# A change to a kernel

A Trainium2 kernel in raw Bass. Each change is traced through the code before it is run; then its result is given, and at the end why.

## The inputs

The reference program's inputs, by name, type and shape:

~~~text
x: float32 [384, 1024]
src: int32 [6528]
dst: int32 [6528]
edge_type_5: int32 [6528]
L0_gnn_edge_type_weights: float32 [4]
L0_gnn_wq: float32 [1024, 1024]
L0_gnn_bq: float32 [1024]
L0_gnn_wk: float32 [1024, 1024]
L0_gnn_bk: float32 [1024]
L0_gnn_wv: float32 [1024, 1024]
L0_gnn_bv: float32 [1024]
L0_gnn_wiq: float32 [1024, 1024]
L0_gnn_biq: float32 [1024]
L0_gnn_wik: float32 [1024, 1024]
L0_gnn_bik: float32 [1024]
L0_gnn_wiv: float32 [1024, 1024]
L0_gnn_biv: float32 [1024]
L0_gnn_wo: float32 [1024, 1024]
L0_gnn_bo: float32 [1024]
L0_ffn_clip_x: float32 [1]
L0_ffn_clip_down: float32 [1]
L0_ffn_w_gate: float32 [352, 1024]
L0_ffn_w_up: float32 [352, 1024]
L0_ffn_w_down: float32 [1024, 352]
~~~

## The kernel

This version passes the check below. Parts that the changes do not touch are left out, as marked.

~~~python
from contextlib import ExitStack
import concourse.bass as bass
from concourse import mybir
F32 = mybir.dt.float32
F32R = mybir.dt.float32r
BF16 = mybir.dt.bfloat16
F16 = mybir.dt.float16
I32 = mybir.dt.int32
I8 = mybir.dt.int8
ALU = mybir.AluOpType
ACT = mybir.ActivationFunctionType
X_AXIS = mybir.AxisListType.X
AXES = (X_AXIS, mybir.AxisListType.XY)
P = 128
N = 384
NT = N // P
C = 1024
KT = C // P
D = 64
HC = C // 2
E = 6528
EC = 56
GROUPS = 13
LISTS = 3
PER_LIST = E // P // LISTS
I_F = 352
I_TILES = [(0, P), (P, P), (2 * P, I_F - 2 * P)]
IT = len(I_TILES)
RING = 4
STAGE = 4
PIECES = [slice(q * C // 4, (q + 1) * C // 4) for q in range(4)]
CV, CIV, CQ, CK, CPAIR, CO = 0, 8, 16, 24, 32, 48
CHUNKS = 56
BACK = 31
AHEAD = 2
TURNED_BACK = (4, 5, 6, 7)
MAGIC = 1.5 * 2.0 ** 23
HALF = 1536.0
HALF_BITS = 0x6600
NO_EDGE = -1e30
LEAST_WEIGHT = 1e-30
QMAX = 127.0
LN_EPS = 1e-5
ROOT_C = 32.0
SCALE = 1.0 / D ** 0.5
BIAS_V, BIAS_Q, BIAS_K, BIAS_IQ, BIAS_IK, BIAS_IV = (KT * i for i in range(6))
def gnn_ffn(nc, x, weights, biases, bias_o, edge_cols, edge_rows, edge_w, clips,
            w_gate_up, w_down, codes, out):
    with ExitStack() as ctx:
        def sb(name, shape, dt):
            return ctx.enter_context(nc.sbuf_tensor(name, shape, dt))
        def sem(name):
            return ctx.enter_context(nc.semaphore(name))
        X = sb("X", [P, NT, C], F32)
        XT = [sb(f"XT{i}", [P, KT, N], F32R) for i in range(2)]
        AT = [sb(f"AT{i}", [P, KT, N], F32R) for i in range(2)]
        QT = [sb(f"QT{i}", [P, KT, N], F32R) for i in range(2)]
        V2 = sb("V2", [P, NT, C], F32)
        stage = sb("stage", [P, STAGE, C], F32)
        ring = [sb(f"ring{i}", [P, RING, C], F32R) for i in range(2)]
        scratch = sb("scratch", [P, 3 * NT * N], F32)
        PT = [[sb(f"PT{h}{i}", [P, NT, N], F32R) for i in range(2)] for h in range(2)]
        Q2 = [[sb(f"Q2{b}{i}", [P, N], F32R) for i in range(2)] for b in range(2)]
        K2 = [sb(f"K2{i}", [P, N], F32R) for i in range(2)]
        ROWS = [slice(h * D, h * D + D) for h in range(2)]
        VA = [sb(f"VA{h}", [P, NT, P], F32R) for h in range(2)]
        guT = sb("guT", [P, KT, 2 * I_F], BF16)
        wdN = sb("wdN", [P, KT, I_F], BF16)
        ident = sb("ident", [P, P], F32)
        wide = sb("wide", [P, 5 * P], BF16)
        tri = sb("tri", [P, P], BF16)
        place = sb("place", [P, EC], I32)
        last_stats = sb("last_stats", [P, 3, 6], F32)
        bounds = sb("bounds", [P, 4], F32)
        bias = sb("bias", [P, 6 * KT], F32)
        edges = sb("edges", [P, 3, EC], I32)
        erow = sb("erow", [2 * EC, P], I32)
        rows = sb("rows", [2 * EC, P], F16)
        sel = sb("sel", [2 * EC, EC], F16)
        later = sb("later", [P, 8, P], BF16)
        turner = sb("turner", [P, P], F16)
        minus = sb("minus", [P, 1], F32)
        eps = sb("eps", [P, 1], F32)
        unclip = sb("unclip", [P, 1], F32)
        scaled_inv = sb("scaled_inv", [P, NT], F32)
        fsc = sb("fsc", [P, 3, 2 * 4, 2], F32)
        ecol = sb("ecol", [P, 8, EC], F32)
        dup = sb("dup", [P, EC], F32)
        diag = sb("diag", [P, P], F32)
        ew = sb("ew", [P, 8, 4], F32)
        clip = sb("clip", [P, 4, 2], F32)
        stats = sb("stats", [P, NT, 2, 6], F32)
        mv = sb("mv", [P, NT, 2], F32)
        rs = sb("rs", [P, 7, NT], F32)
        sums = sb("sums", [P, 3], F32)
# ... lines 96 to 101 left out
        PS = ctx.enter_context(nc.psum_tensor("PS", [P, 8, HC], F32))
        PROJ, TPOSE, OUT = 0, 2, 1
        def score_bank(p, h, m):
            return 2 + h * NT + m if p < 7 else 2 + (2 * m + h) % 4
        def turn_bank(p, h, m):
            return 2 + h * NT + m if p < 7 else 2 + (h * NT + m) % 4
        INNER_V = ((7, 6, 5), (0, 1, 4))
        KEYS = 4
# ... lines 110 to 113 left out
        FFN_BUF = (2, 0, 1, 2, 0, 1, 0, 1)
        FFN_LANDED = (32, 32, 32, 48, 64, 64, 96, 80)
        SM = [scratch[:, h * NT * N:(h + 1) * NT * N].rearrange("p (t n) -> p t n", t=NT) for h in range(2)]
        mask = scratch[:, 2 * NT * N:3 * NT * N].rearrange("p (t n) -> p t n", t=NT)
        bo_bc = scratch[:, C + I_F:2 * C + I_F]
        at = KT * N // 2
# ... lines 120 to 130 left out
        row_part = [V2[:, m, 0:HC] for m in range(NT)]
        blank = scratch[:, 3 * C:3 * C + N].rearrange("p (a n) -> p a n", a=1)
        tables = [scratch[:, 0:NT * N], scratch[:, NT * N:2 * NT * N],
                  PT[0][0][:, :, :].rearrange("p t n -> p (t n)").bitcast(F32)]
        mask_flat = scratch[:, 2 * NT * N:3 * NT * N]
        gu_ps = PS[:, 2, :].bitcast(F16).rearrange("p (k i) -> p k i", k=KT)
        DN_BANK = (6, 2, 0)
        wdT = stage[:, 2:4, :].rearrange("p s c -> p (s c)").bitcast(BF16)[:, 0:IT * C].rearrange("p (i c) -> p i c", i=IT)
        def dn_ps(i):
            return PS[:, DN_BANK[i], :].bitcast(BF16)
        WO, GATE, UP, DOWN, RED = ((0, 6), (7, 4), (5, (2, 4))), (2, 5, 1), (0, 7, 3), ((6, 2, 3, 4), (0, 5, 1, 7)), (5, 4)
        DIRECT, SPREAD = (5, 1, 7), 2
        ROW_PIECES = (slice(0, HC // 2), slice(HC // 2, HC))
        TURNED = ((1, 0, 7), (3, 6, 4))
        V_BANK = (7, 6, 0, 1, 0, 1, 0, 1)
        FIRST = (4, 5, 6, 0, 1, 2, 3, 7)
        def x_turned(k):
            return PS[:, k, 0:N].rearrange("p (m n) -> p m n", m=NT) if k < 7 else PS[:, 4:4 + NT, N:HC]
        xt_tile = [[XT[i][:, k, :].rearrange("p (m n) -> p m n", m=NT) for k in range(KT)] for i in range(2)]
        def wo_chunk(c):
            if c < RING:
                return [ring[i][:, c, :] for i in range(2)]
            area, at_c = (QT, (c - RING) * C) if c < 7 else (AT, 0)
            return [area[i][:, :, :].rearrange("p k n -> p (k n)")[:, at_c:at_c + C] for i in range(2)]
        def turned(hf, m):
            return PS[:, TURNED[hf][m], :].rearrange("p (k n) -> p k n", k=4)
        stage_in = [sem(f"stage_in{i}") for i in range(STAGE)]
        w_high = sem("w_high")
        w_low = sem("w_low")
        w_used = sem("w_used")
        x_in = [sem(f"x_in{i}") for i in range(NT)]
        edges_in = sem("edges_in")
        small_in = sem("small_in")
        bc_in = sem("bc_in")
        bo_added = sem("bo_added")
        consts = sem("consts")
        dve_chain = sem("dve_chain")
        act_chain = sem("act_chain")
        sums_in = sem("sums_in")
        var_ready = sem("var_ready")
        root_ready = sem("root_ready")
        y_ready = sem("y_ready")
        t_full = sem("t_full")
        t_high = sem("t_high")
        t_low = sem("t_low")
        proj_high = sem("proj_high")
        proj_low = sem("proj_low")
        acc_free = sem("acc_free")
        rows_ready = sem("rows_ready")
        cols_ready = sem("cols_ready")
        blank_ready = sem("blank_ready")
        kind_ready = sem("kind_ready")
        codes_blank = [sem(f"codes_blank{b}") for b in range(LISTS)]
        place_ready = sem("place_ready")
        scattered = [sem(f"scattered{b}") for b in range(LISTS)]
        code_back = [sem(f"code_back{b}") for b in range(LISTS)]
        pool_chain = sem("pool_chain")
        key_full = sem("key_full")
        key_used = sem("key_used")
        ffn_in = [sem(f"ffn_in{i}") for i in range(3)]
        iv_full = sem("iv_full")
# ... lines 192 to 240 left out
        class Chain:
            def __init__(self, eng, s):
                self.eng, self.sem, self.n = eng, s, 0
            def link(self, ins):
                ins.then_inc(self.sem, 1)
                self.n = self.n + 1
            def join(self):
                self.eng.wait_ge(self.sem, self.n)
            def step(self, ins):
                self.link(ins)
                self.join()
        block = ctx.enter_context(nc.Block())
        @block.sync
        def _(sp):
            def load(c, slot):
                sp.dma_start(stage[:, slot, :], weights[bass.ds(c, 1), :, :].rearrange("c p n -> p (c n)")
                             ).then_inc(stage_in[slot], 16)
            def load_ffn(s, taken):
                if taken:
                    sp.wait_ge(ffn_evac, taken)
                i, j = s // 4, s % 4
                buf = FFN_BUF[s]
                if j < IT:
                    sp.dma_start(gu_in[buf], w_gate_up[IT * i + j:IT * i + j + 1, :, :].rearrange(
                        "s p (b n) -> p (s b) n", b=2)).then_inc(ffn_in[buf], 16)
                sp.dma_start(dn_in[buf], w_down[s:s + 1, :, :].rearrange("s p n -> p (s n)")
                             ).then_inc(ffn_in[buf], 16)
            for t in range(NT):
                sp.dma_start(X[:, t, :], x[t * P:(t + 1) * P, :]).then_inc(x_in[t], 16)
            for c in range(STAGE):
                load(c, c)
            sp.wait_ge(blank_ready, 1)
            for b in range(LISTS):
                sp.dma_start(codes[b].rearrange("(m p n) -> p m n", m=NT, p=P), blank.to_broadcast([P, NT, N])
                             ).then_inc(codes_blank[b], 16)
            def chunks(first, last):
                with sp.Fori(first // STAGE, last // STAGE) as i:
                    for j in range(STAGE):
                        sp.wait_ge(w_low, STAGE * i + (j - STAGE + 1))
                        load(STAGE * i + j, j)
            def next_chunk(c):
                sp.wait_ge(w_low, c - STAGE + 1)
                load(c, c % STAGE)
# ... lines 284 to 311 left out
        def _(pool):
# ... lines 313 to 332 left out
            pool.affine_select(out=turner[:, :], in_=turner[:, :], compare_op=ALU.not_equal, fill=1.0,
                               base=0, pattern=[[-1, P]], channel_multiplier=1).then_inc(consts, 1)
            pool.memset(blank, 0.0).then_inc(blank_ready, 1)
            chain = Chain(pool, pool_chain)
            chain.step(pool.affine_select(out=sel[:, :], in_=sel[:, :], compare_op=ALU.not_equal, fill=float(N),
                                          base=0, pattern=[[-1, EC]], channel_multiplier=1))
            pool.affine_select(out=sel[:, :], in_=sel[:, :], compare_op=ALU.not_equal, fill=1.0,
                               base=-EC, pattern=[[-1, EC]], channel_multiplier=1).then_inc(rows_ready, 1)
            SRC, DST, KEY, TYP, NEG, VAL, SPARE = range(7)
# ... lines 342 to 344 left out
            chain.link(pool.tensor_copy(ecol[:, DST, :], edges[:, 1, :]))
            chain.step(pool.tensor_scalar(ecol[:, TYP, :], edges[:, 2, :], 4.0, -1.0, ALU.min, ALU.add))
            chain.link(pool.tensor_scalar(ecol[:, KEY, :], ecol[:, SRC, :], float(N), None, ALU.mult))
            chain.step(pool.tensor_scalar(ecol[:, NEG, :], ecol[:, TYP, :], 0.0, 4.0, ALU.is_lt, ALU.mult))
            chain.link(pool.tensor_tensor(ecol[:, KEY, :], ecol[:, KEY, :], ecol[:, DST, :], ALU.add))
            chain.step(pool.tensor_tensor(ecol[:, TYP, :], ecol[:, TYP, :], ecol[:, NEG, :], ALU.add))
            pool.sem_inc(cols_ready, 1)
            def edge_values():
                parts = (VAL, NEG, SPARE, SPARE + 1)
                pool.wait_ge(kind_ready, 1)
                for w, to in enumerate(parts):
                    chain.link(pool.tensor_scalar(ecol[:, to, :], ecol[:, TYP, :], float(w), ew[:, 5, w:w + 1],
                                                  ALU.is_equal, ALU.mult))
                chain.join()
                chain.link(pool.tensor_tensor(ecol[:, VAL, :], ecol[:, VAL, :], ecol[:, NEG, :], ALU.add))
                chain.step(pool.tensor_tensor(ecol[:, SPARE, :], ecol[:, SPARE, :], ecol[:, SPARE + 1, :], ALU.add))
                chain.step(pool.tensor_tensor(ecol[:, VAL, :], ecol[:, VAL, :], ecol[:, SPARE, :], ALU.add))
            def low(c, slot):
                pool.wait_ge(w_high, c + 1)
                for piece in PIECES:
                    ins = pool.tensor_tensor(ring[1][:, slot, piece], stage[:, slot % STAGE, piece],
                                             ring[0][:, slot, piece].bitcast(F32), ALU.subtract)
                ins.then_inc(w_low, 1)
            pool.wait_ge(y_ready, NT + 1)
            for c in range(CIV + 1):
                low(c, c % RING)
            edge_values()
            low(CIV + 1, (CIV + 1) % RING)
            pool.wait_ge(place_ready, 1)
            for i in range(PER_LIST):
                for b in range(LISTS):
                    t = b * PER_LIST + i
                    if i:
                        pool.wait_ge(scattered[b], 16 * i)
                    else:
                        pool.wait_ge(codes_blank[b], 16)
                    pool.indirect_dma_start(codes[b].rearrange("(n a) -> n a", a=1),
                                            bass.IndirectOffsetOnAxis(ap=place[:, t:t + 1], axis=0),
                                            ecol[:, VAL, t:t + 1], None, bounds_check=N * N - 1, oob_is_err=False
# ... lines 384 to 394 left out
            def spare_low(c):
                pool.wait_ge(w_high, c + 1)
                high, low_part = wo_chunk(c - CO)
                pool.tensor_tensor(low_part, stage[:, c % STAGE, :], high.bitcast(F32), ALU.subtract).then_inc(w_low, 1)
            def pair_v(u):
                for h, r in enumerate(ROWS):
                    if u:
                        pool.wait_ge(o_full, 2 * u + h - 1)
                    pool.tensor_copy(VA[h][:, :, r], V2[:, :, u * P + h * D:u * P + h * D + D]).then_inc(vp_high, 1)
                    pool.wait_ge(vp_high, 2 * u + h + 1)
                    pool.sem_inc(vp_seen, 1)
                    pool.tensor_tensor(VA[h][:, :, ROWS[1 - h]], V2[:, :, u * P + h * D:u * P + h * D + D],
                                       VA[h][:, :, r].bitcast(F32), ALU.subtract).then_inc(vp_low, 1)
            pair_v(0)
            for c in range(CPAIR + 4, 40):
# ... lines 410 to 421 left out
            for m in range(NT):
                pool.wait_ge(row_scaled, m + 1)
                for cs in ROW_PIECES:
                    pool.tensor_tensor(X[:, m, cs], row_part[m][:, cs], X[:, m, cs], ALU.add).then_inc(row_out, 1)
        @block.scalar
        def _(act):
            chain = Chain(act, act_chain)
            act.dma_start(edges[:, :, :], edge_cols).then_inc(edges_in, 16)
            act.dma_start(erow[:, :], edge_rows).then_inc(edges_in, 16)
            act.dma_start(bias[:, :], biases).then_inc(small_in, 16)
            act.dma_start(ew[:, 0, :], edge_w.rearrange("(a n) -> a n", a=1).to_broadcast([P, 4])
                          ).then_inc(small_in, 16)
# ... lines 434 to 437 left out
            def high(c2, c, slot):
                act.wait_ge(stage_in[slot % STAGE], 16 * (c2 + 1))
                act.wait_ge(w_used, c + 1)
                act.activation(ring[0][:, slot, :], stage[:, slot % STAGE, :], ACT.Copy).then_inc(w_high, 1)
            def spare_high(c):
                act.wait_ge(stage_in[c % STAGE], 16 * (c // STAGE + 1))
                act.wait_ge(w_used, RING + (CO if c == CHUNKS - 1 else CO - 1))
                act.activation(wo_chunk(c - CO)[0], stage[:, c % STAGE, :], ACT.Copy).then_inc(w_high, 1)
            def t_take(tau, bank, dst):
                act.wait_ge(t_full, tau + 1)
                act.activation(dst, PS[:, bank, 0:N], ACT.Copy).then_inc(t_high, 1)
            def root(var, m):
                act.activation(rs[:, 1, m:m + 1], var, ACT.Sqrt, scale=0.25, bias=eps[:, 0:1]).then_inc(root_ready, 1)
            act.wait_ge(var_ready, 1)
            root(mv[:, 0, 1:2], 0)
# ... lines 453 to 469 left out
            def early(dst, chunk0, bias0):
                with act.Fori(0, 2) as i:
                    for j in range(4):
                        high(i + ((chunk0 + AHEAD + j) // STAGE), 4 * i + (chunk0 + AHEAD + j), (j + AHEAD) % RING)
                        act.wait_ge(w_used, 4 * i + (RING + chunk0 + j + 1))
                        act.activation(dst[0][:, bass.ds(4 * i + j, 1), :].rearrange("p k n -> p (k n)"),
                                       PS[:, PROJ + j % 2, 0:N], ACT.Identity,
                                       bias=bias[:, bass.ds(4 * i + (bias0 + j), 1)]).then_inc(proj_high, 1)
            act.wait_ge(small_in, 3 * 16)
            def ffn_take(s):
                i, j = s // 4, s % 4
                act.wait_ge(ffn_q, s + 1)
                act.activation(wdN[:, s, :], dn_half[FFN_BUF[s]], ACT.Identity, bias=minus[:, 0:1]).then_inc(down_packed, 1)
                if j < IT:
                    i0, iw = I_TILES[j]
                    act.wait_ge(ffn_full, IT * i + j + 1)
                    act.activation(guT[:, :, I_F * i + i0:I_F * i + i0 + iw], gu_ps[:, :, 0:iw], ACT.Identity,
                                   bias=minus[:, 0:1]).then_inc(ffn_evac, 1)
            for s in range(8):
                high((s + AHEAD) // STAGE, s + AHEAD, (s + AHEAD) % RING)
                if s == 1:
                    chain.step(act.activation(ew[:, 1, :], ew[:, 0, :], ACT.Abs))
                    chain.step(act.activation(ew[:, 2, :], ew[:, 1, :], ACT.Exp, scale=-1.0))
                elif s == 2:
                    act.activation(ew[:, 3, :], ew[:, 2, :], ACT.Ln, bias=1.0).then_inc(soft_in, 1)
                elif s == 3:
                    act.activation(clip[:, 1, :], clip[:, 0, :], ACT.Exp, scale=-1.0).then_inc(soft_in, 1)
                elif s == 7:
                    ffn_take(0)
                act.wait_ge(w_used, RING + s + 1)
                act.activation(AT[0][:, s, :], PS[:, V_BANK[s], 0:N], ACT.Identity,
                               bias=bias[:, BIAS_V + s:BIAS_V + s + 1]).then_inc(proj_high, 1)
            for s in range(8):
                high((s + CIV + AHEAD) // STAGE, s + CIV + AHEAD, (s + AHEAD) % RING)
# ... lines 504 to 508 left out
                    for m in range(NT):
                        if m < NT - 1:
                            act.wait_ge(iv_full, 2 * (s // 4) + m + 1)
                        else:
                            act.wait_ge(w_used, RING + CIV + s + 1)
                        act.activation(V2[:, m, s // 4 * HC:(s // 4 + 1) * HC], PS[:, INNER_V[s // 4][m], :], ACT.Copy
                                       ).then_inc(acc_free, 1)
            early(QT, CQ, BIAS_Q)
            early(AT, CK, BIAS_K)
            def q_high(t):
                act.wait_ge(w_used, 2 * t + (RING + CPAIR + 1))
                act.activation(Q2[t % 2][0][:, :], PS[:, PROJ, 0:N], ACT.Identity,
                               bias=bias[:, BIAS_IQ + t:BIAS_IQ + t + 1]).then_inc(proj_high, 1)
            def k_high(t):
                act.wait_ge(w_used, 2 * t + (RING + CPAIR + 2))
                act.activation(K2[0][:, :], PS[:, PROJ + (t < 2), 0:N], ACT.Identity,
                               bias=bias[:, BIAS_IK + t:BIAS_IK + t + 1]).then_inc(proj_high, 1)
            def exps(p, h):
                act.wait_ge(greatest_in, 2 * p + h + 1)
                for m in range(NT):
                    ins = act.activation(SM[h][:, m, :], SM[h][:, m, :], ACT.Exp, scale=-1.0,
                                         bias=smx[:, 0, h * NT + m:h * NT + m + 1],
                                         accum_out=smx[:, 2, h * NT + m:h * NT + m + 1])
                ins.then_inc(exp_done, 1)
            def o_take(u, h):
                r = slice(h * D, h * D + D)
                act.wait_ge(o_full, 2 * u + h + 1)
                act.activation(XT[0][r, u, :], PS[r, OUT, 0:N], ACT.Identity,
                               bias=bias[r, BIAS_IV + u:BIAS_IV + u + 1]).then_inc(o_high, 1)
            def probs_high(u, h):
                for m in range(NT):
                    t_take(6 * u + (KT + h * NT + m), turn_bank(u, h, m), PT[h][0][:, m, :])
            def pair_high(c):
                high(c // STAGE, c, c % RING)
# ... lines 543 to 591 left out
            for m in range(NT):
# ... lines 593 to 597 left out
                if m < NT - 1:
                    act.wait_ge(mean_ready, m + 1)
                    act.activation(V2[:, m, :], X[:, m, :], ACT.Identity, bias=nmean[:, m:m + 1]).then_inc(centred, 1)
                    act.wait_ge(centred, m + 1)
                    act.wait_ge(inv_ready, m + 1)
# ... lines 603 to 619 left out
            def down_take(i):
                iw = I_TILES[i][1]
                act.wait_ge(down_full, i + 1)
                act.activation(wdT[0:iw, i, :], dn_ps(i)[0:iw, :], ACT.Copy).then_inc(down_ready, 1)
# ... lines 624 to 639 left out
        def _(pe):
            pe.sem_inc(w_used, RING)
            pe.wait_ge(consts, 11)
            def keep_clock(n, columns=slice(0, N), bank=0):
                for _ in range(n):
                    pe.matmul(PS[:, bank, columns], wide[:, 0:P], wide[:, 0:columns.stop - columns.start],
                              start=True, stop=True)
# ... lines 647 to 658 left out
            def passes(outs, lhs, rhs, start, stop):
                for n, (a, b) in enumerate(((0, 0), (0, 1), (1, 0))):
                    ins = pe.matmul(outs, lhs[a], rhs[b], start=start and n == 0, stop=stop and n == 2,
                                    skip_group_check=True)
                return ins
            def begin(c, a):
                pe.wait_ge(w_low, c + 1)
                if a is not None:
                    pe.wait_ge(proj_low, a + 1)
            def part(slot, bank, src, ks):
                w = [ring[i][:, slot, :].rearrange("p (k o) -> p k o", k=KT) for i in range(2)]
                for k in ks:
                    ins = passes(PS[:, PROJ + bank, 0:N], [w[i][:, k, :] for i in range(2)],
                                 [src[i][:, k, :] for i in range(2)], k == 0, k == KT - 1)
                return ins
            def finish(ins):
                ins.then_inc(w_used, 1)
            def project(c, a, slot, src):
                begin(c, a)
                finish(part(slot, slot % 2, src, range(KT)))
            def ffn_turn(s):
                if s % 4 == IT:
                    return
                n = IT * (s // 4) + s % 4
                pe.wait_ge(ffn_q, s + 1)
                if n:
                    pe.wait_ge(ffn_evac, n)
                buf, iw = FFN_BUF[s], I_TILES[s % 4][1]
                for k in range(KT):
                    ins = pe.transpose(gu_ps[:, k, 0:iw], gu_half[buf][0:iw, k // 4, k % 4 * P:(k % 4 + 1) * P],
                                       turner[0:iw, 0:iw])
                ins.then_inc(ffn_full, 1)
            def keys(g):
                if g > 1:
                    pe.wait_ge(key_used, g - 1)
                for n in range(4):
                    e = 4 * g + n
                    ins = pe.matmul(PS[:, KEYS + g % 2, n * P:(n + 1) * P],
                                    sel[:, e:e + 1].to_broadcast([2 * EC, P]), rows[:, :], start=True, stop=True,
                                    skip_group_check=True)
                ins.then_inc(key_full, 1)
# ... lines 700 to 703 left out
                def rest(n):
                    k = FIRST[n]
                    if s == 0:
                        pe.wait_ge(t_low, 2 + n + 1)
                    pe.matmul(outs, w[0][:, k, :], XT[1][:, k, :], start=False, stop=False, skip_group_check=True)
                def low_weight(n):
                    k = FIRST[n]
                    return pe.matmul(outs, w[1][:, k, :], XT[0][:, k, :], start=False, stop=n == KT - 1,
                                     skip_group_check=True)
# ... lines 713 to 740 left out
            for c in range(8):
                i, j = c // 4, c % 4
                pe.wait_ge(w_low, CIV + c + 1)
                if i == 0:
                    pe.wait_ge(proj_low, 2 * j + 4)
                w = [ring[s][:, c % RING, :].rearrange("p (k o) -> p k o", k=2) for s in range(2)]
                for m in range(NT):
                    if c == 0 and m == 2:
                        pe.wait_ge(key_used, 13)
                    if c == 4 and m == 0:
                        pe.wait_ge(proj_low, 8 + 2)
                    for k2 in range(2):
                        k = 2 * j + k2
# ... lines 754 to 756 left out
                        ins.then_inc(iv_full, 1)
                finish(ins)
                if c < 6:
                    ffn_turn(c + 2)
            pe.wait_ge(acc_free, NT + 1)
            project(CQ, 8, 0, XT)
            pe.wait_ge(acc_free, 2 * NT)
            for c in range(CQ + 1, CK):
                project(c, c - CQ + 8, c % RING, XT)
            with pe.Fori(0, 2) as i:
                for j in range(4):
                    project(4 * i + (CK + j), 4 * i + (16 + j), j, XT)
            def score(p, tiles):
                for m in tiles:
                    for n, (a, b) in enumerate(((0, 0), (0, 1), (1, 0))):
                        for h, r in enumerate(ROWS):
                            ins = pe.matmul(PS[:, score_bank(p, h, m), 0:N], Q2[p % 2][a][r, m * P:(m + 1) * P],
                                            K2[b][r, :], start=n == 0, stop=n == 2)
                            if n == 2:
                                ins.then_inc(s_full[h], 1)
            def turn_probs(u, h):
                pe.wait_ge(p_ready, 2 * u + h + 1)
                for m in range(NT):
                    if u == 7 and (h, m) > (1, 0):
                        pe.wait_ge(t_low, 2 + KT + 6 * u + m)
                    for n in range(NT):
                        ins = pe.transpose(PS[:, turn_bank(u, h, m), n * P:(n + 1) * P],
                                           SM[h][:, n, m * P:(m + 1) * P], ident[:, :])
                    ins.then_inc(t_full, 1)
            def weigh(u, h):
                pe.wait_ge(vp_low, 2 * u + h + 1)
                if u or h:
                    pe.wait_ge(o_low, 2 * u + h)
                pe.wait_ge(t_low, 2 + KT + 6 * u + NT * (h + 1))
                for m in range(NT):
                    for s in range(2):
                        ins = pe.matmul(PS[:, OUT, 0:N], VA[h][:, m, :], PT[h][s][:, m, :],
                                        start=(m, s) == (0, 0), stop=(m, s) == (NT - 1, 1))
                ins.then_inc(o_full, 1)
            def pair_part(c, ks, bank=0):
                return part(c % RING, bank, QT if c % 2 == 0 else AT, ks)
            def pair_project(c, bank=0):
                finish(pair_part(c, range(KT), bank))
            project(32, 24, 0, QT)
            project(33, 25, 1, AT)
            begin(34, 26)
            pair_part(34, range(0, 6))
            pe.wait_ge(proj_low, 2 + 26)
            score(0, range(NT))
            finish(pair_part(34, range(6, 8)))
            begin(35, 27)
            pair_project(35, 1)
            turn_probs(0, 0)
            turn_probs(0, 1)
            begin(36, 28)
            pair_project(36)
            pe.wait_ge(proj_low, 2 + 28)
            weigh(0, 0)
            for u in range(5):
                pe.wait_ge(proj_low, 2 + 2 * u + 28)
                pe.wait_ge(t_low, 2 + KT + 6 * u + 6)
                score(u + 1, range(NT))
                begin(37 + 2 * u, 2 * u + 30)
# ... lines 820 to 826 left out
            def output(m, hf, js):
                for j in js:
                    w = [chunk[:, :].rearrange("p (k o) -> p k o", k=2) for chunk in wo_chunk(4 * hf + j)]
                    if m == 0 or (m, hf) == (1, 0):
                        pe.wait_ge(w_low, CO + 4 * hf + j + 1)
                        pe.wait_ge(o_low, 4 * (j + 1))
                    for k2 in range(2):
                        k = 2 * j + k2
                        ins = passes(PS[:, WO[m][hf], :], [XT[i][:, k, m * P:(m + 1) * P] for i in range(2)],
                                     [w[i][:, k2, :] for i in range(2)], k == 0, k == KT - 1)
                    if j == 3:
                        ins.then_inc(wo_full, 1)
            pe.wait_ge(proj_low, 2 + 38)
            pe.wait_ge(t_low, 2 + KT + 6 * 6)
            score(6, range(NT))
# ... lines 842 to 845 left out
            turn_probs(6, 1)
            pe.wait_ge(proj_low, 2 + 40)
            output(0, 0, (0, 1))
            weigh(6, 0)
# ... lines 850 to 870 left out
            def output_last(g):
                if g:
                    pe.wait_ge(x_added, 4)
                cs = slice(g * HC // 2, (g + 1) * HC // 2)
                for j in range(4):
                    w = [chunk[:, :].rearrange("p (k o) -> p k o", k=2) for chunk in wo_chunk(4 + j)]
                    for k2 in range(2):
                        k = 2 * j + k2
                        ins = passes(PS[:, WO[2][1][g], cs], [XT[i][:, k, 2 * P:3 * P] for i in range(2)],
                                     [w[i][:, k2, cs] for i in range(2)], k == 0, k == KT - 1)
                ins.then_inc(wo_full, 1)
            def turn_y(m, hf):
                pe.wait_ge(y_scaled, m + 1 if m < NT - 1 else NT + hf)
                for k in range(4):
                    kc = 4 * hf + k
                    ins = pe.transpose(turned(hf, m)[:, k, :], V2[:, m, kc * P:(kc + 1) * P], ident[:, :])
                ins.then_inc(yt_full, 1)
            def spread_max(n, at_col, turns):
                pe.wait_ge(red_t, turns)
                pe.transpose(PS[:, RED[n], 0:P], gmx[:, at_col:at_col + 1].to_broadcast([P, P]), ident[:, :]
                             ).then_inc(red_b, 1)
# ... lines 892 to 909 left out
            def gate_up(g, i, ks, ms=slice(0, N)):
                i0, iw = I_TILES[i]
                for k in ks:
                    ins = pe.matmul(PS[0:iw, (GATE, UP)[g][i], ms], guT[:, k, g * I_F + i0:g * I_F + i0 + iw],
                                    xqT[:, k, ms], start=(k == 0 and ms.start == 0), stop=(k == KT - 1 and ms.stop == N),
                                    skip_group_check=True)
                return ins
# ... lines 917 to 957 left out
            def down_in(i):
                pe.wait_ge(down_ready, max(i + 1, 2))
                pe.wait_ge(hq_ready, i + 1)
            def direct(m, i):
                iw = I_TILES[i][1]
                ins = pe.matmul(PS[:, DIRECT[m], :], hq[0:iw, i, m * P:(m + 1) * P], wdT[0:iw, i, 0:HC],
                                start=(i == 0), stop=(i == IT - 1), skip_group_check=True)
                if i == IT - 1:
                    ins.then_inc(row_full, 1)
            def down(n):
                j = TURNED_BACK[n]
                for i, (_, iw) in enumerate(I_TILES):
                    ins = pe.matmul(PS[:, DOWN[0][n], 0:N], wdT[0:iw, i, j * P:(j + 1) * P], hq[0:iw, i, :],
                                    start=(i == 0), stop=(i == IT - 1), skip_group_check=True)
                ins.then_inc(d_full, 1)
            def turn_back(n):
                pe.wait_ge(d_scaled, n + 1)
                if n:
                    pe.wait_ge(row_scaled, n)
                for m in range(NT):
                    ins = pe.transpose(PS[:, DOWN[1][n], m * P:(m + 1) * P], down_t[n][:, m * P:(m + 1) * P], ident[:, :])
                ins.then_inc(back_full, 1)
# ... lines 980 to 991 left out
        def _(dve):
# ... lines 993 to 995 left out
            def root_first(var, m):
                chain.link(dve.tensor_scalar(rs[:, 0, m:m + 1], var, LN_EPS, 0.25, ALU.add, ALU.mult))
            def root_turn(n, m):
                dve.wait_ge(root_ready, n)
                chain.link(dve.reciprocal(rs[:, 4, m:m + 1], rs[:, 1, m:m + 1]))
            def root_next(m):
                chain.link(dve.scalar_tensor_tensor(rs[:, 3, m:m + 1], rs[:, 4, m:m + 1], rs[:, 0, m:m + 1],
                                                    rs[:, 1, m:m + 1], ALU.mult, ALU.add))
            def root_last(m):
                chain.link(dve.reciprocal(rs[:, 2, m:m + 1], rs[:, 3, m:m + 1]))
            def norm(m, cs=slice(0, C)):
                dve.tensor_scalar(V2[:, m, cs], X[:, m, cs], mv[:, m, 0:1], rs[:, 2, m:m + 1],
                                  ALU.subtract, ALU.mult).then_inc(y_ready, 1)
            dve.wait_ge(x_in[0], 16)
            for g in range(2):
# ... lines 1011 to 1046 left out
            def t_rest(tau, bank, high, low):
                dve.wait_ge(t_high, tau + 1)
                dve.tensor_tensor(low, PS[:, bank, 0:N], high.bitcast(F32), ALU.subtract).then_inc(t_low, 1)
            for n, k in enumerate(FIRST):
                dve.wait_ge(t_high, n + 1)
                dve.tensor_tensor(xt_tile[1][k], x_turned(k), xt_tile[0][k].bitcast(F32), ALU.subtract).then_inc(t_low, 1)
            SRC, DST, KEY, TYP, NEG, VAL = range(6)
            def tile_low(a, k, b, dst, col):
                dve.wait_ge(proj_high, a + 1)
                at_k = [dst[s][:, bass.ds(k, 1), :].rearrange("p k n -> p (k n)") for s in range(2)]
                dve.scalar_tensor_tensor(at_k[1], PS[:, PROJ + b, 0:N], bias[:, bass.ds(col, 1)],
                                         at_k[0].bitcast(F32), ALU.add, ALU.subtract).then_inc(proj_low, 1)
            dve.wait_ge(small_in, 3 * 16)
            def once(g):
                if g > 1:
                    dve.wait_ge(key_used, g - 1)
                dve.wait_ge(key_full, g + 1)
                for n in range(4):
                    e = 4 * g + n
                    ins = dve.scalar_tensor_tensor(later[:, g % 2 * 4 + n, :], PS[:, KEYS + g % 2, n * P:(n + 1) * P],
                                                   ecol[:, KEY, e:e + 1], tri[:, :], ALU.is_equal, ALU.mult,
                                                   accum_out=dup[:, e:e + 1])
                ins.then_inc(key_used, 1)
# ... lines 1070 to 1086 left out
            def low(c):
                dve.wait_ge(w_high, c + 1)
                dve.tensor_tensor(ring[1][:, c % RING, :], stage[:, c % STAGE, :], ring[0][:, c % RING, :].bitcast(F32),
                                  ALU.subtract).then_inc(w_low, 1)
            def kind_weights():
                dve.wait_ge(soft_in, 1)
                chain.step(dve.scalar_tensor_tensor(ew[:, 4, :], ew[:, 0, :], 0.0, ew[:, 3, :], ALU.max, ALU.add))
                dve.tensor_scalar(ew[:, 5, :], ew[:, 4, :], 1.0 / SCALE, LEAST_WEIGHT, ALU.mult, ALU.max
                                  ).then_inc(kind_ready, 1)
            for s in range(8):
# ... lines 1097 to 1100 left out
                if s == 6:
                    dve.wait_ge(key_used, GROUPS)
                    used = slice(0, LISTS * PER_LIST)
                    dve.scalar_tensor_tensor(place[:, used], dup[:, used], 2.0 ** 20, ecol[:, KEY, used], ALU.mult, ALU.add
                                             ).then_inc(place_ready, 1)
                if s == 5:
# ... lines 1107 to 1116 left out
            for s in range(8):
                low(CQ + 2 + s)
                if s < 2 * NT:
                    m, cs = s // 2, slice(s % 2 * HC, (s % 2 + 1) * HC)
                    dve.tensor_tensor(X[:, m, cs], X[:, m, cs], bo_bc[:, cs], ALU.add).then_inc(bo_added, 1)
                tile_low(s + 8, s, s % 2, QT, s + BIAS_Q)
            dve.wait_ge(soft_in, 2)
            chain.step(dve.tensor_scalar(clip[:, 2, :], clip[:, 1, :], 1.0, None, ALU.add))
            chain.step(dve.tensor_scalar(unclip[:, :], clip[:, 2, 0:1], QMAX, None, ALU.mult))
            chain.step(dve.reciprocal(clip[:, 3, :], clip[:, 2, :]))
            chain.step(dve.tensor_scalar(clip[:, 2, :], clip[:, 3, :], 1.0 / QMAX, None, ALU.mult))
            def k_tile(s):
                if CK + 2 + s < BACK:
                    low(CK + 2 + s)
                tile_low(s + 16, s, s % 2, AT, s + BIAS_K)
            def edge_base():
                for b in range(LISTS):
                    dve.wait_ge(codes_blank[b], 16)
                dve.wait_ge(kind_ready, 1)
                chain.link(dve.tensor_scalar(diag[:, :], ident[:, :], 0.0, NO_EDGE, ALU.is_equal, ALU.mult))
                chain.step(dve.memset(mask_flat, NO_EDGE))
                for m in range(NT):
                    chain.link(dve.scalar_tensor_tensor(mask[:, m, m * P:(m + 1) * P], ident[:, :], ew[:, 5, 3:4],
                                                        diag[:, :], ALU.mult, ALU.add))
                chain.join()
            def edges_over(b):
                dve.wait_ge(code_back[b], 16)
                chain.step(dve.copy_predicated(mask_flat, tables[b].bitcast(I32), tables[b]))
            for s in range(7):
                k_tile(s)
                if s == 1:
                    edge_base()
            edges_over(0)
            k_tile(7)
            edges_over(1)
            def q_low(t):
                dve.wait_ge(proj_high, 2 * t + 25)
                dve.scalar_tensor_tensor(Q2[t % 2][1][:, :], PS[:, PROJ, 0:N], bias[:, BIAS_IQ + t:BIAS_IQ + t + 1],
                                         Q2[t % 2][0][:, :].bitcast(F32), ALU.add, ALU.subtract).then_inc(proj_low, 1)
            def k_low(t):
                dve.wait_ge(proj_high, 2 * t + 26)
                dve.scalar_tensor_tensor(K2[1][:, :], PS[:, PROJ + (t < 2), 0:N], bias[:, BIAS_IK + t:BIAS_IK + t + 1],
                                         K2[0][:, :].bitcast(F32), ALU.add, ALU.subtract).then_inc(proj_low, 1)
            def masked(p, h, tiles):
                for m in tiles:
                    dve.wait_ge(s_full[h], NT * p + m + 1)
                    dve.sem_inc(s_seen, 1)
                    ins = dve.tensor_tensor_reduce(SM[h][:, m, :], PS[:, score_bank(p, h, m), 0:N], mask[:, m, :],
                                                   -SCALE, 3e38, ALU.add, ALU.min,
                                                   smx[:, 0, h * NT + m:h * NT + m + 1])
                    if (p, m) == (7, 0):
                        ins.then_inc(s_free, 1)
                    if m == NT - 1:
                        ins.then_inc(greatest_in, 1)
            def normalise(p, h):
                hs = slice(h * NT, (h + 1) * NT)
                dve.wait_ge(exp_done, 2 * p + h + 1)
                chain.step(dve.reciprocal(smx[:, 3, hs], smx[:, 2, hs]))
                for m in range(NT):
                    ins = dve.tensor_scalar(SM[h][:, m, :], SM[h][:, m, :], smx[:, 3, h * NT + m:h * NT + m + 1],
                                            None, ALU.mult)
                ins.then_inc(p_ready, 1)
            def o_rest(u, h):
                r = ROWS[h]
                dve.wait_ge(o_high, 2 * u + h + 1)
                chain.step(dve.scalar_tensor_tensor(XT[1][r, u, :], PS[r, OUT, 0:N], bias[r, BIAS_IV + u:BIAS_IV + u + 1],
                                                    XT[0][r, u, :].bitcast(F32), ALU.add, ALU.subtract))
                dve.tensor_tensor(XT[1][r, u, :], PS[ROWS[1 - h], OUT, 0:N], XT[1][r, u, :].bitcast(F32), ALU.add
                                  ).then_inc(o_low, 1)
            def probs_low(u, h):
                for m in range(NT):
                    t_rest(6 * u + (KT + h * NT + m), turn_bank(u, h, m), PT[h][0][:, m, :], PT[h][1][:, m, :])
# ... lines 1189 to 1224 left out
            def greatest(n):
                dve.wait_ge(red_b, n + 1)
                chain.step(dve.tensor_reduce(gmx[:, 9 + n:10 + n], PS[:, RED[n], 0:P], X_AXIS, ALU.max))
                return dve.reciprocal(gmx[:, 11 + n:12 + n], gmx[:, 9 + n:10 + n])
            most, least, over, under = (smx[:, c, :] for c in range(4))
            for m in range(NT):
# ... lines 1231 to 1238 left out
                for n, cs, acc in parts:
# ... lines 1240 to 1244 left out
                    dve.tensor_tensor_reduce(X[:, m, cs], acc, X[:, m, cs], 1.0, -3e38,
                                             ALU.add, ALU.max, to).then_inc(x_added, 1)
                    dve.wait_ge(x_added, t + 1)
                    chain.link(dve.bn_stats(last_stats[:, n, :] if m == NT - 1 else stats[:, m, n, :], X[:, m, cs]))
# ... lines 1249 to 1286 left out
            def last_y(hf):
                cs = slice(hf * HC, (hf + 1) * HC)
                dve.tensor_scalar(V2[:, NT - 1, cs], X[:, NT - 1, cs], mv[:, NT - 1, 0:1], scaled_inv[:, NT - 1:NT],
                                  ALU.subtract, ALU.mult).then_inc(y_scaled, 1)
            dve.wait_ge(inv_ready, NT)
            dve.wait_ge(y_scaled, NT - 1)
# ... lines 1293 to 1295 left out
            def widen(src, dst):
                return dve.tensor_copy(dst, src)
# ... lines 1298 to 1336 left out
            for n, j in enumerate(TURNED_BACK):
                cs = slice(j * P, (j + 1) * P)
                dve.wait_ge(back_full, n + 1)
                dve.tensor_tensor(X[:, :, cs], PS[:, DOWN[1][n], 0:N].rearrange("p (m n) -> p m n", m=NT), X[:, :, cs],
                                  ALU.add).then_inc(y_out, 1)
NAMES = ["x", "weights", "biases", "bias_o", "edge_cols", "edge_rows", "edge_w", "clips",
         "w_gate_up", "w_down"]
# ... lines 1344 to 1347 left out
    def tiles(w):
        return np.asarray(w).reshape(KT, P, KT, P).transpose(0, 3, 2, 1).reshape(KT, P, C)
    def halves(w):
        return np.asarray(w).reshape(2, HC, 4, 2, P).transpose(0, 2, 4, 3, 1).reshape(8, P, C)
# ... lines 1352 to 1370 left out
def kernel(**inputs):
# ... lines 1372 to 1376 left out
    args = [nc.dram_tensor(f"in_{n}", arrays[f"in_{n}"].shape, mybir.dt.from_np(arrays[f"in_{n}"].dtype),
                           kind="ExternalInput").ap() for n in NAMES]
    out = nc.dram_tensor("out", (N, C), F32, kind="ExternalOutput").ap()
    codes = [nc.dram_tensor(f"codes{b}", (N * N,), F32, kind="Internal").ap() for b in range(LISTS)]
# ... lines 1381 to 1384 left out
~~~

## The check

Each version is built for the chip and then run in the instruction-level simulator with its race detector on. The run must end, and the outputs must be finite and agree with the reference within bounds. A version can fail by a data race, a semaphore race, a deadlock, NaN or inf, wrong values, a read of memory that it has not written, or a refusal by the build. The simulator fills memory that was never written with NaN and refuses most reads of bytes that still belong to an earlier tile.

## Change 1, to the kernel above

~~~diff
--- before.py
+++ after.py
@@ -61,7 +61,7 @@
         scratch = sb("scratch", [P, 3 * NT * N], F32)
         PT = [[sb(f"PT{h}{i}", [P, NT, N], F32R) for i in range(2)] for h in range(2)]
         Q2 = [[sb(f"Q2{b}{i}", [P, N], F32R) for i in range(2)] for b in range(2)]
-        K2 = [sb(f"K2{i}", [P, N], F32R) for i in range(2)]
+        K2 = [[sb(f"K2{h}{i}", [P, N], F32R) for i in range(2)] for h in range(2)]
         ROWS = [slice(h * D, h * D + D) for h in range(2)]
         VA = [sb(f"VA{h}", [P, NT, P], F32R) for h in range(2)]
         guT = sb("guT", [P, KT, 2 * I_F], BF16)
@@ -77,7 +77,7 @@
         erow = sb("erow", [2 * EC, P], I32)
         rows = sb("rows", [2 * EC, P], F16)
         sel = sb("sel", [2 * EC, EC], F16)
-        later = sb("later", [P, 8, P], BF16)
+        later = wdN[:, 4:8, :].rearrange("p a b -> p (a b)")[:, 0:8 * P].rearrange("p (n q) -> p n q", n=8)
         turner = sb("turner", [P, P], F16)
         minus = sb("minus", [P, 1], F32)
         eps = sb("eps", [P, 1], F32)
@@ -173,6 +173,7 @@
         t_full = sem("t_full")
         t_high = sem("t_high")
         t_low = sem("t_low")
+        beside_zero = sem("beside_zero")
         proj_high = sem("proj_high")
         proj_low = sem("proj_low")
         acc_free = sem("acc_free")
@@ -365,6 +366,12 @@
                     ins = pool.tensor_tensor(ring[1][:, slot, piece], stage[:, slot % STAGE, piece],
                                              ring[0][:, slot, piece].bitcast(F32), ALU.subtract)
                 ins.then_inc(w_low, 1)
+            pool.wait_ge(blank_ready, 1)
+            for h in range(2):
+                for i in range(2):
+                    r = ROWS[1 - h]
+                    ins = pool.tensor_copy(K2[h][i][r, :], blank[r, 0, :])
+            ins.then_inc(beside_zero, 1)
             pool.wait_ge(y_ready, NT + 1)
             for c in range(CIV + 1):
                 low(c, c % RING)
@@ -521,8 +528,10 @@
                                bias=bias[:, BIAS_IQ + t:BIAS_IQ + t + 1]).then_inc(proj_high, 1)
             def k_high(t):
                 act.wait_ge(w_used, 2 * t + (RING + CPAIR + 2))
-                act.activation(K2[0][:, :], PS[:, PROJ + (t < 2), 0:N], ACT.Identity,
-                               bias=bias[:, BIAS_IK + t:BIAS_IK + t + 1]).then_inc(proj_high, 1)
+                for h, r in enumerate(ROWS):
+                    ins = act.activation(K2[h][0][r, :], PS[r, PROJ + (t < 2), 0:N], ACT.Identity,
+                                         bias=bias[r, BIAS_IK + t:BIAS_IK + t + 1])
+                ins.then_inc(proj_high, 1)
             def exps(p, h):
                 act.wait_ge(greatest_in, 2 * p + h + 1)
                 for m in range(NT):
@@ -769,9 +778,9 @@
             def score(p, tiles):
                 for m in tiles:
                     for n, (a, b) in enumerate(((0, 0), (0, 1), (1, 0))):
-                        for h, r in enumerate(ROWS):
-                            ins = pe.matmul(PS[:, score_bank(p, h, m), 0:N], Q2[p % 2][a][r, m * P:(m + 1) * P],
-                                            K2[b][r, :], start=n == 0, stop=n == 2)
+                        for h in range(2):
+                            ins = pe.matmul(PS[:, score_bank(p, h, m), 0:N], Q2[p % 2][a][:, m * P:(m + 1) * P],
+                                            K2[h][b][:, :], start=n == 0, stop=n == 2)
                             if n == 2:
                                 ins.then_inc(s_full[h], 1)
             def turn_probs(u, h):
@@ -801,6 +810,7 @@
             project(33, 25, 1, AT)
             begin(34, 26)
             pair_part(34, range(0, 6))
+            pe.wait_ge(beside_zero, 1)
             pe.wait_ge(proj_low, 2 + 26)
             score(0, range(NT))
             finish(pair_part(34, range(6, 8)))
@@ -1155,8 +1165,11 @@
                                          Q2[t % 2][0][:, :].bitcast(F32), ALU.add, ALU.subtract).then_inc(proj_low, 1)
             def k_low(t):
                 dve.wait_ge(proj_high, 2 * t + 26)
-                dve.scalar_tensor_tensor(K2[1][:, :], PS[:, PROJ + (t < 2), 0:N], bias[:, BIAS_IK + t:BIAS_IK + t + 1],
-                                         K2[0][:, :].bitcast(F32), ALU.add, ALU.subtract).then_inc(proj_low, 1)
+                for h, r in enumerate(ROWS):
+                    ins = dve.scalar_tensor_tensor(K2[h][1][r, :], PS[r, PROJ + (t < 2), 0:N],
+                                                   bias[r, BIAS_IK + t:BIAS_IK + t + 1],
+                                                   K2[h][0][r, :].bitcast(F32), ALU.add, ALU.subtract)
+                ins.then_inc(proj_low, 1)
             def masked(p, h, tiles):
                 for m in tiles:
                     dve.wait_ge(s_full[h], NT * p + m + 1)
~~~

### Trace

1. The hunks, in order.
- `K2` becomes four [128, 384] F32R tiles `K2[h][i]`, two more than before.
- `later` stops being its own tile and becomes a view of `wdN[:, 4:8, :]`, shape [128, 8, 128] BF16.
- New semaphore `beside_zero`.
- GpSimd waits `blank_ready >= 1`, copies `blank[r, 0, :]` into `K2[h][i][ROWS[1 - h], :]` four times, and increments `beside_zero`.
- `k_high` (ScalarE) issues two 64-partition activations into `K2[h][0][r, :]`; `proj_high` rides on the second.
- `score` (TensorE) uses all 128 partitions of `Q2` and `K2[h][b]`.
- TensorE waits `beside_zero >= 1` before `score(0, ...)`.
- `k_low` (VectorE) issues two 64-partition ops into `K2[h][1][r, :]`; `proj_low` rides on the second.

2. Space. Added: 2 × 384 × 4 = 3072 bytes per partition. Removed: `later`, 8 × 128 × 2 = 2048. Net growth is 1024 bytes. Printed large tiles: X 12288, XT/AT/QT 73728, V2 12288, stage 16384, ring 32768, scratch 13824, PT 18432, Q2 6144, K2 6144, VA 3072, guT 11264, wdN 5632, sum 211968. Small ones: ident 512, wide 1280, tri 256, place 224, last_stats 72, bounds 16, bias 192, edges 672, erow 512, rows 256, sel 112, turner 256, four of 4/4/4/12 = 24, fsc 192, ecol 1792, dup 224, diag 512, ew 128, clip 32, stats 144, mv 24, rs 84, sums 12, sum 7528. Total 219496. The Trainium skill, "SBUF — State Buffer", gives about 208 KiB = 212992 after a 16 KiB scratch, and 229376 active. The passing version held 218472, above 212992, so that figure is not the limit here; the limit and the tiles of lines 96 to 101 are left out. The margin cannot be formed; a refusal for space stays possible but unshown.

3. The view. `wdN[:, 4:8, :]` holds 4 × 352 = 1408 elements; `later` takes the first 1024. Slot s of `wdN` starts at (s − 4) × 352: slot 4 covers 0..351, slot 5 352..703, slot 6 704..1055, slot 7 lies outside. In bounds, contiguous, BF16 on both sides.

4. Do the writes of `later` collide with the writes of `wdN[:, 4..6, :]`? Writers of `later`: `once(g)` on VectorE, g = 0..12, `later[:, g % 2 * 4 + n, :]`, with `key_used` on the last of four. No printed line reads `later`; only `accum_out=dup` is used. Writer of `wdN[:, s, :]`: `ffn_take(s)` on ScalarE, after `act.wait_ge(ffn_q, s + 1)` and, for j < 3, the write is issued before the `ffn_full` wait. So the order must come from earlier ScalarE waits. `ffn_take(0)` runs at s == 7 of the first loop and touches slot 0, outside the view. The calls for 1..7 are left out (lines 504 to 508 and `ffn_step`).

5. What chain is printed? TensorE at c == 0, m == 2 has `pe.wait_ge(key_used, 13)`, then `finish(ins)` raising `w_used` to RING + 8 + 1 = 13, then `ffn_turn(c + 2)`. `ffn_turn(2)` gives n = 2 and raises `ffn_full` to 3, after `key_used` = 13. `ffn_take(2)` has `act.wait_ge(ffn_full, IT * i + j + 1)` = 3. `ffn_turn(4)` needs `ffn_evac >= 3`, and `ffn_evac` counts takes with j < 3; n = 3 for s = 4, waited as `ffn_full >= 4` in `ffn_take(4)`, so counts fix the order 0, 1, 2, 4, 5, 6. `ffn_take(4)` is therefore issued after the `ffn_full >= 3` wait of `ffn_take(2)`, which follows `key_used` = 13, the completion of `once(12)`. Slots 4..6 are written after the last write of `later`. The pair is ordered by these printed waits. Later readers of `wdN` follow `down_packed`, and each slot is fully rewritten, so no mask data survives.

6. The copy from `blank`. `blank` is `scratch[:, 3072:3456]`, written by `pool.memset(blank, 0.0).then_inc(blank_ready, 1)`. The new `pool.wait_ge(blank_ready, 1)` orders the read after it, across Q7 cores too. The sync queue waits for the same value and there is a single increment, so both waits are unambiguous. The copies write disjoint tiles, partitions 64..127 for h = 0 and 0..63 for h = 1, same partitions in and out. GpSimd writing an F32R tile from F32 matches `pool.tensor_copy(VA[h][:, :, r], V2[...])` in form, all SBUF, starts at 0 and 64.

7. Who overwrites `blank` afterwards? `mask_flat` is scratch 2304..3455 and contains it: `dve.memset(mask_flat, NO_EDGE)` in `edge_base`. Is the GpSimd read finished first? `edge_base` runs after `k_tile(1)`, late on VectorE. VectorE earlier waits `w_high >= c + 1` in `low(CQ + 2 + s)`, c up to 25; `high` for chunk 25 waits `w_used >= 26`, from TensorE projections that waited `w_low`, whose first increments sit on GpSimd `low(0)` instructions issued after the copies. The Trainium skill, "GPSIMD Engine Reference", says each core takes its instructions in turn and completion needs all eight cores, so completion of `low(0)` covers the copies. `bo_bc` is 1376..2399 and misses `blank`. The read precedes the memset.

8. `beside_zero` has one increment, on the fourth copy, and one wait for 1. By the same rule the fourth copy completing... covers h = 0 copies only through per-core order: cores 4..7 finish the h = 0 copies before signalling on the fourth, which all eight must do. The copies wait only on `blank_ready`, raised earlier on the same engine, so no cycle forms. The following `pool.wait_ge(y_ready, NT + 1)` is untouched.

9. `k_high` and `k_low`. Counts are unchanged: one `proj_high`, one `proj_low` per t. t = 0: waits `w_used >= 38`, reads bank 1; t = 2: bank 0; `k_low` waits `proj_high >= 26`, then 28, up to 40 at t = 7. The increment on the second instruction covers the first because the Trainium skill, "PSUM — Partial Sum Buffer", gives ScalarE and VectorE as strict FIFO. The two instructions touch disjoint tiles and partitions. In `k_low` the PSUM input, pointer scalar, SBUF input and output all start at partition 0 or all at 64, as in `o_rest`. VectorE reads the bank only after both ScalarE reads. They write rows `ROWS[h]`; the zero rows are never rewritten in printed lines.

10. `score`. out = sum over 128 partitions of Q × K; rows of the other head meet zeros, so head h keeps its 64 terms. `Q2` is fully written by `q_high` and `q_low` and finite, so 0 × Q is 0. Every row of `K2[h][b]` is written before `score(0)`: zeros by `beside_zero`, data by `proj_low >= 28`. Banks and start flags are as before; for p = 7, (2m + h) % 4 differs between h. Overwrite of `K2` at t + 1 follows `w_used` from a later matmul, in program order after `score`.

11. Weighing. No printed line gives a certain fault. The riskiest new access is the `wdN[:, 4..6]` write over `later`, closed by `pe.wait_ge(key_used, 13)` through `ffn_full >= 3`. Next come the 1024 extra bytes against an unseen limit, and the four copies signalled by one increment. The forecast is a pass.

Verdict before the run: it passes the check (chance of passing: 66 in 100).

### Result

The version failed with a data race.

~~~text
RaceCondition: Serialization hazard (Pool instruction with Q7 core 0 reading SBUF partitions 64-79 then Pool instruction with Q7 core 4 reading SBUF partitions 64-79): the earlier instruction is Pool instruction #35 and engine Pool is only synchronized with Pool instructions through #33 when the current instruction issues; two Q7 cores both reading, or both writing, the same 16 SBUF partitions at the same time can corrupt data and hang the Pool engine (seen on trn2 hardware). Make the Pool engine wait for the earlier instruction's completion before it issues the current one.
Earlier instruction:
I-223 :  PL TensorCopy out=[dt.float32r@K201_set+24576:[[384, 64], [1, 384]]] in=[dt.float32@scratch_set+224256:[[3456, 64], [1, 384]]] 
Current instruction:
I-228 :  PL TensorTensor wait:S[w_high]>=1 out=[dt.float32r@ring1_set:[[4096, 128], [1, 256]]] in=[dt.float32@stage_set:[[4096, 128], [1, 256]], dt.float32@ring0_set:[[4096, 128], [1, 256]]] op=AluOpType.subtract 
~~~

## Trying a fix

The message pairs Pool #35, the copy into `K2[0][1]` (tile `K201`), with the first subtraction of `low(0, 0)`, I-228. For h = 0, `r` is `ROWS[1]`, partitions 64-127. Q7 cores are counted from the operand's start partition, so core 0 reads 64-79 of `blank`, while I-228 starts at partition 0 and gives 64-79 to core 4. I-228 waits only on `w_high`, which says nothing of the copies, and Pool is synchronized through #33 only. The same holds for the copy into `K2[0][0]`. The h = 1 copies start at 0 and keep the ordinary mapping. `beside_zero` is awaited by TensorE alone. Here Pool must wait for the copies before the first instruction that, with the other mapping, reads, or writes, the same 16 partitions as they do. One wait after the last copy supplies this for all later Pool work.

~~~diff
--- before.py
+++ after.py
@@ -373,4 +373,5 @@
                     ins = pool.tensor_copy(K2[h][i][r, :], blank[r, 0, :])
             ins.then_inc(beside_zero, 1)
+            pool.wait_ge(beside_zero, 1)
             pool.wait_ge(y_ready, NT + 1)
             for c in range(CIV + 1):
~~~

`beside_zero` rises once, on the fourth copy. Cores 0 to 3 carry all four copies in order, so its completion covers the h = 0 pair before `low(0, 0)` issues. The copies need only `blank_ready`, so the wait adds no cycle, and no count or space total changes. The remaining risk is a second fault that the early stop hid, in `later` over `wdN`, the halved `K2` writes or left-out lines; the printed waits order these, so a pass is likely. Chance of passing: 82 in 100.

The patched version passed the check.

The pass confirms that one wait on `beside_zero`, before the first `low`, removes the reported hazard; the patched version was not run on a chip. The patch cures the fault and keeps the whole change. The try says that the printed waits order the left-out lines too; printed waits cannot show that, and for those lines only the pass speaks. It gives up any overlap of the copies with later GpSimd work. The same wait placed after `pool.wait_ge(y_ready, NT + 1)` would also precede `low(0, 0)`; that was not tested.

## Why change 1 failed

The deciding rule comes from the message: two Q7 cores must not both read, or both write, the same 16 partitions at once, whatever the tensor. The Trainium skill, "GPSIMD Engine Reference", adds that consecutive GpSimd instructions are no barrier between cores. Before the change every printed GpSimd compute instruction started at partition 0, so each core kept its own 16 partitions. The message says that such a pair can corrupt data and hang the Pool engine, as seen on trn2 hardware.

The trace in hindsight. Step 6 went wrong: the copy "matches `pool.tensor_copy(VA[h][:, :, r], V2[...])` in form, all SBUF, starts at 0 and 64". In `VA[h][:, :, r]` the slice `r` cuts the free axis and all 128 partitions are used; in `K2[h][i][r, :]` it cuts partitions. The new h = 0 copies were the only printed GpSimd compute instructions starting at partition 64, so the comparison closed nothing.

Step 8 then assumed "cores 4..7 finish the h = 0 copies". That was false: cores are counted from the operand's start partition, so cores 0..3 handle them.

Steps 7 and 8 examined the copies and `low(0)` only as a completion chain for other engines. Neither asked whether GpSimd waits for the copies before `low(c, c % RING)`. Step 11's "No printed line gives a certain fault" was therefore false: the copies and `low` are both printed, with no such wait between them. Step 4 names `ffn_step`, which no printed line shows. The byte sums and semaphore counts recount correctly; the `later` view and the added space remain in the patched version, which passed.

To carry over. When a change gives GpSimd compute instructions operands with different start partitions, check the pairs in either order. Where two of them both read, or both write, the same 16 partitions through different Q7 cores, GpSimd itself must be ordered behind the completion of the earlier one before it issues the later one, even on unrelated tensors and for reads alone.
